# A change to a kernel

A Trainium2 kernel in raw Bass for eight cores. Each change is traced through the code before it is run; then its result is given, and at the end why.

## The inputs

From the reference program:

~~~python
kernel_name = 'mk_xattn_ffn_d1_seqx_r2_94c7ef'
~~~

The reference program's inputs, by name, type and shape, before any split over the cores:

~~~text
x: float32 [16, 224, 512]
ctx_1024: float32 [16, 750, 512]
mask_BxS2_ik0: int32 [16, 750]
L0_xattn_Wq: float32 [512, 512]
L0_xattn_bq: float32 [512]
L0_xattn_Wk: float32 [512, 512]
L0_xattn_bk: float32 [512]
L0_xattn_Wv: float32 [512, 512]
L0_xattn_bv: float32 [512]
L0_xattn_Wo: float32 [512, 512]
L0_xattn_bo: float32 [512]
L0_ffn_w_gate: float32 [2048, 512]
L0_ffn_w_up: float32 [2048, 512]
L0_ffn_w_down: float32 [512, 2048]
~~~

## The kernel

This version passes the check below. Parts that the changes do not touch are left out, as marked.

~~~python
from contextlib import ExitStack, contextmanager
import concourse.bass as bass
from concourse import mybir
ALU = mybir.AluOpType
ACT = mybir.ActivationFunctionType
AX = mybir.AxisListType
F32 = mybir.dt.float32
F32R = mybir.dt.float32r
BF16 = mybir.dt.bfloat16
I16 = mybir.dt.int16
I32 = mybir.dt.int32
CORES = 8
P = 128
BATCH, SQ, SK, H = 16, 224, 750, 512
B = BATCH // CORES
NH, HD = 16, 32
INNER = 2048
# ... lines 18 to 24 stand in the diff
STARTS = [SK - WIN, SK - 2 * WIN, SK - 3 * WIN, 0]
OVERLAP = 4 * WIN - SK
# ... lines 27 to 31 left out
SCALE = HD ** -0.5
MASKED = -(2.0 ** 100)
# ... lines 34 to 39 stand in the diff
FFN_WEIGHTS = ("gate", "up", "down")
HALF = INNER // 2
# ... lines 42 to 47 stand in the diff
def cleared_semaphores(nc, tag):
    taken = []
    def sem(name):
        taken.append(nc.alloc_semaphore(name=tag + name))
        return taken[-1]
# ... lines 53 to 56 left out
class Ternary:
    def __init__(self, nc, c, d, ctx):
        sem = lambda n: ctx.enter_context(nc.semaphore("t_" + n))
# ... lines 60 to 64 left out
        self.done = [[sem(f"done{m}_{k}") for k in range(CHUNKS)] for m in range(3)]
    def raw(self, m, k):
        return self.c["raw"][m % 2][:, k * CF:(k + 1) * CF]
    def load(self, sp, m, k):
        if m == 2:
            sp.wait_ge(self.done[0][k], 1)
# ... lines 71 to 76 left out
    def total_of(self, m):
        return self.c["bank"][6][:, 480 + CHUNKS * m:480 + CHUNKS * (m + 1)]
    def total(self, pe, m):
        pe.wait_ge(self.summed, CHUNKS * (m + 1))
        self.nc.tensor.matmul(self.total_of(m), self.c["ones"][:], self.c["part"][:, m, :], start=True, stop=True,
                              skip_group_check=True).then_inc(self.totalled, 1)
    def mean(self, dve, m):
# ... lines 84 to 87 left out
        nc.vector.tensor_scalar(c["wmean"][:, m:m + 1], c["wsum"][:, m:m + 1], 1.0 / (INNER * H), 1e-5,
                                ALU.mult, ALU.max).then_inc(self.mean_chain, 1)
        dve.wait_ge(self.mean_chain, 2 * m + 2)
        nc.vector.reciprocal(c["winv"][:, m:m + 1], c["wmean"][:, m:m + 1]).then_inc(self.inverted, 1)
    def integers(self, act, m, k):
        act.wait_ge(self.inverted, m + 1)
        self.nc.scalar.activation(self.chunk(m, k).bitcast(I16), self.raw(m, k), ACT.Copy,
                                  scale=self.c["winv"][:, m:m + 1]).then_inc(self.scaled[k], 1)
    def signs(self, dve, m, k):
        dve.wait_ge(self.scaled[k], 1)
        t = self.chunk(m, k)
        self.nc.vector.tensor_scalar(t, t.bitcast(I16), -1.0, 1.0, ALU.max, ALU.min).then_inc(self.done[m][k], 1)
    def ternary(self, dve, m, k):
        t, nth = self.chunk(m, k), CHUNKS * m + k + 1
        dve.wait_ge(self.inverted, m + 1)
        self.nc.vector.tensor_scalar(t.bitcast(I16), self.raw(m, k), self.c["winv"][:, m:m + 1], 1.0,
                                     ALU.mult, ALU.min).then_inc(self.rounded, 1)
        dve.wait_ge(self.rounded, nth)
        self.nc.vector.tensor_scalar(t, t.bitcast(I16), -1.0, None, ALU.max).then_inc(self.done[m][k], 1)
    def ready(self, pe, m):
        for k in range(CHUNKS):
            pe.wait_ge(self.done[m][k], 1)
    def chunk(self, m, k):
        return self.flat(m)[:, k * CF:(k + 1) * CF]
# ... lines 112 to 147 stand in the diff
        self.xq_turned, self.xq_placed = sem("xq_turned"), sem("xq_placed")
        self.gu_ready, self.sl_ready, self.h_ready = sem("gu_ready"), sem("sl_ready"), sem("h_ready")
        self.chain_b, self.hq_ready, self.dq_ready = sem("chain_b"), sem("hq_ready"), sem("dq_ready")
        self.h_scaled = [sem(f"h_scaled{g}") for g in range(2)]
        self.h_rest_placed = sem("h_rest_placed")
        self.h_turned, self.h_placed, self.d_ready, self.y_ready = sem("h_turned"), sem("h_placed"), sem("d_ready"), sem("y_ready")
# ... lines 154 to 192 stand in the diff
            pe.wait_ge(self.xq_placed, t + 1)
        if t == 0 and n == 0:
# ... lines 195 to 274 stand in the diff
        self.nc.vector.drain()
        self.nc.vector.bn_aggr(self.mv[:], self.stats[:]).then_inc(self.chain_a, 1)
        dve.wait_ge(self.chain_a, self.CA * t + 1)
        self.nc.vector.tensor_scalar(self.veps[:], self.mv[:, 1:2], EPS, None, ALU.add).then_inc(self.veps_ready, 1)
    def scaled(self, dve, t):
        dve.wait_ge(self.rstd_ready, t + 1)
        self.nc.vector.tensor_scalar(self.xn, self.x1[t], self.mv[:, 0:1], self.rstd[:], ALU.subtract, ALU.mult).then_inc(self.chain_a, 1)
        dve.wait_ge(self.chain_a, self.CA * t + 2)
        self.nc.vector.tensor_reduce(self.amax[:], self.xn, AX.X, ALU.max, apply_absolute_value=True).then_inc(self.chain_a, 1)
    def quantised(self, dve, t):
        dve.wait_ge(self.tern.mean_chain, 4)
        dve.wait_ge(self.chain_a, self.CA * t + 3)
# ... lines 287 to 293 stand in the diff
        at_least(dve, self.xq_turned, t - 1)
        self.nc.vector.tensor_scalar(self.xq[t % 2].bitcast(I16), self.xn, self.qs[:, 1:2], 127.0, ALU.mult, ALU.min).then_inc(self.xq_scaled, 1)
        dve.wait_ge(self.xq_scaled, t + 1)
# ... lines 297 to 340 stand in the diff
            for t in range(TILES):
                self.biased(pool, t)
        if n == 4:
            self.power(pool, 0)
# ... lines 345 to 351 stand in the diff
        self.power(pool, 3)
# ... lines 353 to 360 left out
    def pe_main(self, pe):
        self.gate_up(pe, 0, 0)
        self.gate_up(pe, 0, 1)
        self.project(pe, 2)
        self.gate_up(pe, 0, 2)
        self.turn_x(pe, 1)
        self.gate_up(pe, 0, 3)
        for t in range(1, TILES):
            self.gate_up(pe, t, 0)
            if t == 1:
# ... lines 371 to 379 stand in the diff
        self.turn_h(pe, TILES - 1, 0)
        self.turn_h(pe, TILES - 1, 1)
        self.down_last(pe)
# ... lines 383 to 389 stand in the diff
        self.silu(act, 0, 1)
        tern.integers(act, 2, 0)
        self.silu(act, 0, 2)
        self.place_x(act, 1)
        tern.integers(act, 2, 1)
        self.silu(act, 0, 3)
        tern.integers(act, 2, 2)
# ... lines 397 to 410 stand in the diff
        self.place_first(act)
        self.place_h(act, TILES - 1, 1)
# ... lines 413 to 425 left out
    def dve_main(self, dve):
        for t in range(TILES):
# ... lines 428 to 453 stand in the diff
            if t == TILES - 1:
# ... lines 455 to 464 left out
class Attention:
    def __init__(self, nc, c, d, ctx):
        sem = lambda n: ctx.enter_context(nc.semaphore("a_" + n))
        self.nc, self.c, self.d = nc, c, d
        bank = c["bank"]
        self.pK, self.pX, self.pQ, self.pV = bank[0:4], bank[4:8], bank[4:8], bank[4:8]
# ... lines 471 to 479 left out
        self.stat_done, self.veps_ready, self.rstd_ready = sem("stat_done"), sem("veps_ready"), sem("rstd_ready")
# ... lines 481 to 503 left out
    def load_x(self, sp, b):
        c, d = self.c, self.d
        at = slice(2 * b * H, 2 * (b + 1) * H)
        sp.dma_start(c["x"][:, at], d["x"][:, at]).then_inc(self.x_loaded[b], 16)
    def load_mask(self, sp, w, loaded):
        sp.wait_ge(self.constant, 7)
        for b in range(B):
            sp.dma_start(self.c["mask_i"][0:P:HD, b, :], self.d["mask"][b:b + 1, STARTS[w]:STARTS[w] + WIN].to_broadcast([P // HD, WIN])).then_inc(loaded, 16)
    def next_loads(self, sp):
# ... lines 513 to 517 left out
        self.load_mask(sp, 0, self.mask_loaded)
# ... lines 519 to 525 stand in the diff
    def pool_constants(self, pool):
        nc, c = self.nc, self.c
        nc.gpsimd.memset(c["ident"][:], 0.0).then_inc(self.constant, 1)
        pool.wait_ge(self.constant, 1)
        nc.gpsimd.affine_select(out=c["ident"][:], in_=c["ident"][:], compare_op=ALU.not_equal, fill=1.0,
                                base=0, pattern=[[-1, P]], channel_multiplier=1).then_inc(self.constant, 1)
        nc.gpsimd.memset(c["half"][:], -0.5).then_inc(self.constant, 1)
# ... lines 533 to 535 left out
        nc.gpsimd.memset(c["mxs"][:], 0.0).then_inc(self.constant, 1)
# ... lines 537 to 543 stand in the diff
                                  accum_out=self.c["early"][:]).then_inc(self.counted, 1)
# ... lines 545 to 548 left out
    def norm(self, dve):
        nc, c = self.nc, self.c
        for j in range(TILES):
            dve.wait_ge(self.x_loaded[j // 2], 16)
            nc.vector.bn_stats(c["stats"][:, j, :], c["x"][:, j * H:(j + 1) * H])
        nc.vector.drain()
        for j in range(TILES):
            ins = nc.vector.bn_aggr(c["mv"][:, j, :], c["stats"][:, j, :])
        ins.then_inc(self.stat_done, 1)
        dve.wait_ge(self.stat_done, 1)
        nc.vector.tensor_scalar(c["veps"][:], c["mv"][:, :, 1], EPS, None, ALU.add).then_inc(self.veps_ready, 1)
        dve.wait_ge(self.constant, 7)
        nc.vector.tensor_copy(c["ident_bf"][:], c["ident"][:]).then_inc(self.ident_bf_done, 1)
# ... lines 562 to 564 left out
        nc.vector.tensor_reduce(c["pick1"][:], c["pick4"][:].rearrange("p (t q) -> p q t", t=PARTS), AX.X, ALU.add).then_inc(self.picked, 1)
# ... lines 566 to 569 left out
            nc.vector.tensor_scalar(c["xhat"][:, j * H:(j + 1) * H], c["x"][:, j * H:(j + 1) * H], c["mv"][:, j, 0:1], c["rstd"][:, j:j + 1],
                                    ALU.subtract, ALU.mult).then_inc(c["normed"], 1)
# ... lines 572 to 591 left out
    def largest(self, dve, i, b, g, mx):
        dve.wait_ge(self.s_ready, i + 1)
        out = mx[:, b, :, 4 * g:4 * g + 4].rearrange("q a j -> q j a")
        self.nc.vector.tensor_reduce(out, self.pS.rearrange("q j (a k) -> q j a k", a=2), AX.X, ALU.max, negate=True).then_inc(self.max_done, 1)
    def parts(self, dve, b, done):
        nc, c = self.nc, self.c
        at_least(dve, self.max_done, done)
        of = c["mx"][:, b].rearrange("q a (g j) -> q a j g", j=4)
        rest = c["mx_rest"][:, b].rearrange("q a (g j) -> q a j g", j=4)
        to = [c["mxs"][:, b].rearrange("q a (j r) -> q a j r", r=HD)[:, :, :, t * QUADS:(t + 1) * QUADS] for t in range(PARTS)]
        nc.vector.tensor_copy(to[0], of).then_inc(self.parted, 1)
        dve.wait_ge(self.parted, 4 * b + 1)
        nc.vector.tensor_tensor(rest, of, to[0], ALU.subtract).then_inc(self.parted, 1)
        nc.vector.tensor_tensor(to[1], of, to[0], ALU.subtract).then_inc(self.parted, 1)
# ... lines 606 to 610 left out
    def normalise(self, dve, n):
# ... lines 612 to 615 left out
        dve.wait_ge(self.inverted, n + 1)
# ... lines 617 to 623 stand in the diff
        for half in range(2):
            of = slice(half * KC // 2, (half + 1) * KC // 2)
            self.nc.scalar.activation(self.c["wq_parts"][0][:, of], self.c["wq"][:, of], ACT.Copy).then_inc(self.wq_high, 1)
    def wq_to_low(self, dve, half):
        dve.wait_ge(self.wq_high, half + 1)
        of = slice(half * KC // 2, (half + 1) * KC // 2)
        self.nc.vector.tensor_tensor(self.c["wq_parts"][1][:, of], self.c["wq"][:, of], self.c["wq_parts"][0][:, of].bitcast(F32),
                                     ALU.subtract).then_inc(self.wq_low, 1)
    def wv_to_high(self, act):
        act.wait_ge(self.wv_loaded, 16)
        self.nc.scalar.activation(self.c["wv_parts"][0], self.c["wv"], ACT.Copy).then_inc(self.wv_high, 1)
# ... lines 635 to 637 left out
    def ctx_to_high(self, act):
        act.wait_ge(self.k_ready, KC)
        self.nc.scalar.activation(self.c["ctx_parts"][0], self.c["ctxT"], ACT.Copy).then_inc(self.ctx_high, 1)
    def ctx_to_low(self, dve):
        dve.wait_ge(self.ctx_high, 1)
        dve.wait_ge(self.k_ready, KC)
# ... lines 644 to 651 stand in the diff
        act.wait_ge(self.bias_loaded, 16)
        self.nc.scalar.activation(self.c["qT"][:, m, :], self.pQ[m][:, 0:TOK], ACT.Identity,
                                  bias=self.c["bias"][:, m:m + 1]).then_inc(self.q_taken, 1)
    def exponentials(self, act, n, half):
# ... lines 656 to 658 left out
        at_least(act, self.o_ready, n - 1)
        self.nc.scalar.activation(self.c["p"][n % 2][:, half], self.pE[:, :, half * SQ:(half + 1) * SQ], ACT.Exp, scale=SCALE,
                                  bias=self.c["mcol"][:, B * b + half:B * b + half + 1]).then_inc(self.p_ready, 1)
    def turn(self, pe, j):
# ... lines 663 to 670 stand in the diff
            pe.wait_ge(self.wq_high, 2)
# ... lines 672 to 674 left out
        for i, (a, b) in enumerate(PRODUCTS):
            for k in range(KC):
                if m == 0 and a == 1 and k % 2 == 0:
                    pe.wait_ge(self.wq_low, k // 2 + 1)
                ins = self.nc.tensor.matmul(self.pQ[m][:, 0:TOK], self.c["wq_parts"][a][:, k, m * P:(m + 1) * P], self.c["xT_parts"][b][:, k, :],
                                            start=(i == 0 and k == 0), stop=(i == 2 and k == KC - 1))
        ins.then_inc(self.q_ready, 1)
    def pe_keys(self, pe, k):
        pe.wait_ge(self.ctx_loaded[k], 16)
        for m in range(KC):
            ins = self.nc.tensor.matmul(self.pK[m][:, 0:KEYS], self.c["wk"][:, k, m * P:(m + 1) * P], self.c["ctxT"][:, k, :],
                                        start=(k == 0), stop=(k == KC - 1))
            if k == KC - 1:
                ins.then_inc(self.k_ready, 1)
    def pe_values(self, pe, j, ks):
# ... lines 690 to 696 left out
        for k in ks:
            for i, (a, b) in enumerate(PRODUCTS):
                ins = self.nc.tensor.matmul(self.pV[j][0:CH, :], self.c["ctx_parts"][a][:, k, j * CH:(j + 1) * CH], self.c["wv_parts"][b][:, k, :],
# ... lines 700 to 702 left out
    def turn_mask(self, pe, written):
        pe.wait_ge(self.mask_ready, written)
        for j in range(2 * B):
            ins = self.nc.tensor.matmul(self.pM[:, j:j + 1], self.c["mbias"][0:1, j // 2, 0, (j % 2) * CH:(j % 2 + 1) * CH],
                                        self.c["ones_bf"][0:1, 0:1], start=True, stop=True, skip_group_check=True)
        ins.then_inc(self.col_ready, 1)
    def scores(self, pe, i, b, g):
# ... lines 710 to 718 left out
        for a in range(2):
            at = b * SQ + a * QT
            for j in range(4):
                ins = self.nc.tensor.matmul(self.pS[:, j, a * WIN:(a + 1) * WIN], c["qT"][rows_of(j), g, at:at + QT],
                                            c["kT"][rows_of(j), g, b * WIN:(b + 1) * WIN], start=False, stop=True, skip_group_check=True)
        ins.then_inc(self.s_ready, 1)
    def turn_maxima(self, pe, b):
# ... lines 726 to 729 left out
        for a in range(2):
            at = b * SQ + a * QT
            ins = self.nc.tensor.transpose(self.pN[:, at:at + QT], self.c["mxs"][:, b, a, :], self.c["ident_bf"][0:QT, 0:QT])
        ins.then_inc(self.nm_turned, 1)
    def turned_scores(self, pe, n):
# ... lines 735 to 740 left out
        for half in range(2):
            at = b * WIN + half * CH
# ... lines 743 to 745 left out
            for j in range(4):
                ins = self.nc.tensor.matmul(self.pE[:, j, half * SQ:(half + 1) * SQ], c["pick"][rows_of(j), g, :],
                                            c["nmT"][rows_of(j), b, :], start=False, stop=True, skip_group_check=True)
        ins.then_inc(self.e_ready, 1)
    def weigh(self, pe, n):
# ... lines 751 to 757 left out
        for half in range(2):
            for j in range(4):
                at = (4 * g + j) * HD
                self.nc.tensor.matmul(out[rows_of(j), 0:SQ], c["v"][:, 2 * b + half, at:at + HD], c["p"][n % 2][:, half, j, :],
                                      start=(half == 0), stop=(half == 1), skip_group_check=True)
        for half in range(2):
            for j in range(4):
                ins = self.nc.tensor.matmul(out[rows_of(j), SQ:2 * SQ], c["ones"][0:CH, 0:HD], c["p"][n % 2][:, half, j, :],
# ... lines 766 to 785 left out
    sem = lambda n: ctx.enter_context(nc.semaphore("f_" + n))
# ... lines 787 to 979 left out
                            nc.vector.tensor_tensor(c["oT"][:, g, b * SQ:(b + 1) * SQ], kept_o[:, 0:SQ], c["rs"][:, n % 2, :], ALU.mult)
# ... lines 981 to 1053 left out
def build(nc, d):
    c = {}
    with ExitStack() as ctx:
        def keep(name, shape, dtype):
            c[name] = ctx.enter_context(nc.sbuf_tensor(name + "_kept", shape, dtype))
            return c[name]
        def under(name, columns):
            with nc.sbuf_tensor(name + "_kept", [P, columns], F32R) as part:
                c[name] = part[:]
        sem = lambda n: ctx.enter_context(nc.semaphore("c_" + n))
# ... lines 1064 to 1070 left out
        keep("half", [P, TILES], F32)
        keep("bias", [P, 2 * KC], F32)
        keep("bo", [P, H], F32)
        keep("bv", [CH, H], F32)
        keep("mask_i", [P, B, WIN], I32)
        keep("mbias", [P, B, 2, WIN], BF16)
# ... lines 1077 to 1086 stand in the diff
        keep("mxs", [QT, B, 2, P], BF16)
        keep("nmT", [P, B, SQ], BF16)
        keep("rs", [P, 2, SQ], F32)
# ... lines 1090 to 1096 stand in the diff
        keep("v", [CH, 2 * B, H], F32)
# ... lines 1098 to 1102 left out
        c["down"] = c["shared"][:, 0:2 * KC * H].bitcast(BF16).rearrange("p (a n) -> p a n", a=IC)
# ... lines 1104 to 1110 stand in the diff
        keep("wv_or_o", [P, KC * H], F32)
        c["wv"] = c["wv_or_o"][:].rearrange("p (c n) -> p c n", c=KC)
        c["oT"] = c["wv_or_o"][:, 0:KC * TOK].rearrange("p (c t) -> p c t", c=KC)
        keep("raw0", [P, FREE], F32)
        under("q_high", KC * (H + TOK))
        keep("raw1", [P, FREE], F32)
        c["raw"] = [c["raw0"][:], c["raw1"][:]]
# ... lines 1118 to 1120 left out
        c["gate"] = keep("gate_bf", [P, KC, INNER], BF16)[:]
# ... lines 1122 to 1129 left out
        c["banks"] = ctx.enter_context(nc.psum_tensor("banks", [P, 8, 512], F32))
# ... lines 1131 to 1133 left out
        def tile(name, shape, dtype):
            return ctx.enter_context(nc.sbuf_tensor("m_" + name, shape, dtype))
# ... lines 1136 to 1154 left out
def kernel(**inputs):
# ... lines 1156 to 1158 left out
    a = {short: np.asarray(inputs[name]) for short, name in _NAMES.items()}
    def by_rows(w):
        return np.ascontiguousarray(w.reshape(-1, P, w.shape[1]).transpose(1, 0, 2).reshape(P, -1))
    shared = {"w" + n: by_rows(a["w" + n]) for n in "qvo"}
    shared.update({n: by_rows(a[n].T) for n in FFN_WEIGHTS})
    shared["bias"] = np.ascontiguousarray(np.concatenate([a["b" + n].reshape(KC, P).T for n in "qk"], axis=1))
    shared.update({n: np.ascontiguousarray(a[n].reshape(1, H)) for n in ("bv", "bo")})
    maps = []
    for core in range(CORES):
# ... lines 1168 to 1174 stand in the diff
    nc = bacc.Bacc("TRN2", target_bir_lowering=False, num_devices=CORES)
    d = {n[3:]: nc.dram_tensor(n, v.shape, mybir.dt.from_np(v.dtype), kind="ExternalInput").ap() for n, v in maps[0].items()}
    d["out"] = nc.dram_tensor("out_0", (TOK, H), F32, kind="ExternalOutput").ap()
    build(nc, d)
    r = run_bass_kernel_spmd(nc, maps, core_ids=list(range(CORES)))
    return np.concatenate([r.results[core]["out_0"].reshape(B, SQ, H) for core in range(CORES)], axis=0)
~~~

## The check

Each version is built for the chip and then run in the instruction-level simulator with its race detector on. The run must end, and the outputs must be finite and agree with the reference within bounds. A version can fail by a data race, a semaphore race, a deadlock, NaN or inf, wrong values, a read of memory that it has not written, or a refusal by the build. The simulator fills memory that was never written with NaN and refuses most reads of bytes that still belong to an earlier tile.

## Change 1, to the kernel above

~~~diff
--- before.py
+++ after.py
@@ -18,7 +18,8 @@
 KC, IC = H // P, INNER // P
 TOK = B * SQ
 QT = SQ // 2
-TILES = TOK // QT
+AT, ROWS = (0, 128, 192, 320), (128, 64, 128, 128)
+TILES, SMALL = len(AT), 1
 WIN = 192
 CH = WIN // 2
 KEYS = B * WIN
@@ -34,6 +35,7 @@
 MAGIC = 12582912.0
 EPS = 1e-5
 NBLK = INNER // 512
+BLOCKS, PIECES, RESULTS, SCALES = (4, 2, 4, 4), (2, 1, 2, 2), (1, 2, 1, 2), (8, 7, 8, 8)
 FREE = INNER * H // P
 CHUNKS = 4
 CF = FREE // CHUNKS
@@ -42,6 +44,8 @@
 def at_least(eng, sem, value):
     if value > 0:
         eng.wait_ge(sem, value)
+def total_of(counts, t):
+    return sum(counts[:t])
 def rows_of(j):
     return slice(j * HD, (j + 1) * HD)
 @contextmanager
@@ -112,36 +116,37 @@
     def flat(self, m):
         return self.c[FFN_WEIGHTS[m]].rearrange("p a n -> p (a n)")
 class Ffn:
-    CA, CB = 7, 8
+    CA = 7
     def __init__(self, nc, c, d, tern, ctx, tile):
         sem = lambda n: ctx.enter_context(nc.semaphore("m_" + n))
         self.nc, self.c, self.d, self.tern, self.att = nc, c, d, tern, None
-        room = c["raw"][1][0:QT]
+        room = c["raw"][1]
         take = lambda at, n: room[:, at:at + n]
         self.h = take(0, INNER)
         self.sl = [take(INNER + i * 512, 512) for i in range(2)]
         self.hq = [take(INNER + 1024 + i * INNER // 2, INNER // 2).bitcast(BF16) for i in range(2)]
         self.y = [take(2 * INNER + 1024 + i * H, H) for i in range(2)]
         at = 2 * INNER + 1024 + 2 * H
-        self.hi = take(at + IC * QT // 2, INNER // 2).bitcast(I16)
-        self.hqT = c["raw"][1][:, at:at + IC * QT // 2].bitcast(BF16).rearrange("p (k t) -> p k t", t=QT)
+        self.hi = take(at + IC * P // 2, INNER // 2).bitcast(I16)
+        self.hqT = take(at, IC * P // 2).bitcast(BF16).rearrange("p (k t) -> p k t", t=P)
         spare = c["late_x"]
-        self.xn = spare[0:QT, 0:H]
-        self.xq = [spare[0:QT, H + i * H // 2:H + (i + 1) * H // 2].bitcast(BF16) for i in range(2)]
-        self.xqT = [spare[:, 2 * H + i * KC * QT // 2:2 * H + (i + 1) * KC * QT // 2].bitcast(BF16)
+        self.xn = spare[:, 0:H]
+        self.xq = [spare[:, H + i * H // 2:H + (i + 1) * H // 2].bitcast(BF16) for i in range(2)]
+        self.xqT = [spare[:, 2 * H + i * KC * P // 2:2 * H + (i + 1) * KC * P // 2].bitcast(BF16)
                     .rearrange("p (c t) -> p c t", c=KC) for i in range(2)]
         self.x1 = [c["x"][:, t * H:(t + 1) * H] for t in range(TILES)]
-        self.unused = tile("unused", [QT, 1], F32)
-        self.stats, self.mv = tile("stats", [QT, 6], F32), tile("mv", [QT, 2], F32)
-        self.veps, self.rstd = tile("veps", [QT, 1], F32), tile("rstd", [QT, 1], F32)
-        self.amax, self.clip, self.qs = tile("amax", [QT, 1], F32), tile("clip", [QT, 1], F32), tile("qs", [QT, 2], F32)
-        self.gu, self.dq = ([tile(f"{n}{t}", [QT, k], F32) for t in range(TILES)] for n, k in (("gu", 2), ("dq", 1)))
-        self.hmax, self.hclip, self.hs = tile("hmax", [QT, NBLK + 1], F32), tile("hclip", [QT, 1], F32), tile("hs", [QT, 2], F32)
+        self.unused = tile("unused", [P, 1], F32)
+        self.stats, self.mv = tile("stats", [P, 6], F32), tile("mv", [P, 2], F32)
+        self.veps, self.rstd = tile("veps", [P, 1], F32), tile("rstd", [P, 1], F32)
+        self.amax, self.clip, self.qs = tile("amax", [P, 1], F32), tile("clip", [P, 1], F32), tile("qs", [P, 2], F32)
+        self.gu, self.dq = ([tile(f"{n}{t}", [P, k], F32) for t in range(TILES)] for n, k in (("gu", 2), ("dq", 1)))
+        self.hmax, self.hclip, self.hs = tile("hmax", [P, NBLK + 1], F32), tile("hclip", [P, 1], F32), tile("hs", [P, 2], F32)
         bank = c["bank"]
         self.pT, self.pX, self.pG, self.pU, self.pD = bank[6], bank[7], bank[0:2], bank[2:4], bank[5]
         self.pH, self.pH0, self.pH1 = (bank[i].bitcast(BF16).rearrange("p (k t) -> p k t", t=P) for i in (4, 6, 7))
-        self.turned_x = self.pT.bitcast(BF16)[:, 0:KC * QT].rearrange("p (c t) -> p c t", c=KC)
-        self.a_ready = sem("a_ready")
+        self.turned_x = self.pT.bitcast(BF16)[:, 0:KC * P].rearrange("p (c t) -> p c t", c=KC)
+        self.swapped = self.pD[:, 0:2]
+        self.a_ready, self.hmax_swapped = sem("a_ready"), sem("hmax_swapped")
         self.x_biased, self.x1_ready, self.chain_a = sem("x_biased"), sem("x1_ready"), sem("chain_a")
         self.veps_ready, self.rstd_ready = sem("veps_ready"), sem("rstd_ready")
         self.xq_scaled, self.xq_ready = sem("xq_scaled"), sem("xq_ready")
@@ -154,39 +159,49 @@
         self.y_stored = [sem(f"y_stored{i}") for i in range(2)]
     def store(self, sp):
         for t in range(TILES - 1):
-            sp.wait_ge(self.y_ready, t + 1)
-            sp.dma_start(self.d["out"][t * QT:(t + 1) * QT, :], self.y[t % 2]).then_inc(self.y_stored[t % 2], 16)
+            sp.wait_ge(self.y_ready, total_of(RESULTS, t + 1))
+            out = self.d["out"][AT[t]:AT[t] + ROWS[t], :]
+            if t != SMALL:
+                sp.dma_start(out, self.y[t % 2]).then_inc(self.y_stored[t % 2], 16)
+            else:
+                for g in range(2):
+                    sp.dma_start(out[:, g * H // 2:(g + 1) * H // 2], self.y[t % 2][64 * g:64 * g + 64, 0:H // 2]).then_inc(self.y_stored[t % 2], 16)
         self.store_last(sp, 0)
     def all_stored(self, sp):
         sp.wait_ge(self.y_stored[0], 16 * TILES // 2)
-        sp.wait_ge(self.y_stored[1], 16 * (TILES // 2 + 1))
+        sp.wait_ge(self.y_stored[1], 16 * TILES)
     def store_last(self, eng, g):
-        eng.wait_ge(self.y_ready, TILES + g)
+        eng.wait_ge(self.y_ready, total_of(RESULTS, TILES - 1) + g + 1)
         at = slice(g * H // 2, (g + 1) * H // 2)
-        eng.dma_start(self.d["out"][(TILES - 1) * QT:TILES * QT, at], self.y[(TILES - 1) % 2][:, at]).then_inc(self.y_stored[1], 16)
+        eng.dma_start(self.d["out"][AT[TILES - 1]:TOK, at], self.y[(TILES - 1) % 2][:, at]).then_inc(self.y_stored[1], 16)
     def biased(self, pool, t):
         pool.wait_ge(self.c["bo_loaded"], 16)
         pool.wait_ge(self.c["normed"], TILES)
-        self.nc.gpsimd.tensor_tensor(self.x1[t], self.x1[t], self.c["bo"][0:QT, :], ALU.add).then_inc(self.x_biased, 1)
+        self.nc.gpsimd.tensor_tensor(self.x1[t], self.x1[t], self.c["bo"][:], ALU.add).then_inc(self.x_biased, 1)
     def power(self, pool, t):
         pool.wait_ge(self.veps_ready, t + 1)
         pool.wait_ge(self.x_biased, TILES)
-        self.nc.gpsimd.tensor_tensor(self.rstd[:], self.veps[:], self.c["half"][0:QT, 0:1], ALU.pow).then_inc(self.rstd_ready, 1)
+        self.nc.gpsimd.tensor_tensor(self.rstd[:], self.veps[:], self.c["half"][:, 0:1], ALU.pow).then_inc(self.rstd_ready, 1)
     def project(self, pe, t):
         pe.wait_ge(self.c["wo_loaded"], 16)
         if self.att:
             pe.wait_ge(self.att["o_taken"], QUADS if t < 2 else UNITS)
         at_least(pe, self.x1_ready, t)
         for k in range(KC):
-            ins = self.nc.tensor.matmul(self.pX[0:QT, :], self.c["oT"][:, k, t * QT:(t + 1) * QT], self.c["wo"][:, k, :],
-                                        start=(k == 0), stop=(k == KC - 1))
+            if t != SMALL:
+                ins = self.nc.tensor.matmul(self.pX, self.c["oT"][:, k, AT[t]:AT[t] + P], self.c["wo"][:, k, :],
+                                            start=(k == 0), stop=(k == KC - 1))
+            else:
+                for g in range(2):
+                    ins = self.nc.tensor.matmul(self.pX[64 * g:64 * g + 64, :], self.c["oT"][:, k, AT[t]:AT[t] + 64], self.c["wo"][:, k, :],
+                                                start=(k == 0), stop=(k == KC - 1), skip_group_check=True)
         ins.then_inc(self.a_ready, 1)
     def turn_x(self, pe, t):
         pe.wait_ge(self.xq_ready, t + 1)
         at_least(pe, self.xq_placed, t)
         pe.wait_ge(self.tern.mean_chain, 5)
         for k in range(KC):
-            ins = self.nc.tensor.transpose(self.turned_x[:, k, :], self.xq[t % 2][:, k * P:(k + 1) * P], self.c["ident_bf"][0:QT, 0:QT])
+            ins = self.nc.tensor.transpose(self.turned_x[:, k, :], self.xq[t % 2][:, k * P:(k + 1) * P], self.c["ident_bf"][:])
         ins.then_inc(self.xq_turned, 1)
     def gate_up(self, pe, t, n):
         if n == 0:
@@ -195,80 +210,101 @@
             self.tern.ready(pe, 1)
             if self.att:
                 pe.wait_ge(self.att["p_ready"], 2 * UNITS)
-        at_least(pe, self.h_ready, NBLK * t + n - 1)
+        at_least(pe, self.h_ready, total_of(BLOCKS, t) + n - 1)
         for pout, w in ((self.pG, self.c["gate"]), (self.pU, self.c["up"])):
             for k in range(KC):
-                ins = self.nc.tensor.matmul(pout[n % 2][0:QT, :], self.xqT[t % 2][:, k, :], w[:, k, n * 512:(n + 1) * 512],
-                                       start=(k == 0), stop=(k == KC - 1))
+                if t != SMALL:
+                    ins = self.nc.tensor.matmul(pout[n % 2], self.xqT[t % 2][:, k, :], w[:, k, n * 512:(n + 1) * 512],
+                                                start=(k == 0), stop=(k == KC - 1))
+                else:
+                    for g in range(2):
+                        at = g * HALF + n * 512
+                        ins = self.nc.tensor.matmul(pout[n % 2][64 * g:64 * g + 64, :], self.xqT[t % 2][:, k, 64 * g:64 * g + 64], w[:, k, at:at + 512],
+                                                    start=(k == 0), stop=(k == KC - 1), skip_group_check=True)
         ins.then_inc(self.gu_ready, 1)
     def hidden_bank(self, t, g):
         return (self.pH, self.pH0)[g if t == TILES - 1 else 0]
     def turn_h(self, pe, t, g):
-        pe.wait_ge(self.hq_ready, 2 * t + g + 1)
+        pe.wait_ge(self.hq_ready, total_of(PIECES, t) + g + 1)
         if g == 0 or t == TILES - 1:
-            at_least(pe, self.h_placed, 2 * t)
+            at_least(pe, self.h_placed, total_of(PIECES, t))
             pe.wait_ge(self.xq_placed, min(t + 1, TILES))
             if t == TILES - 1:
                 pe.wait_ge(self.x1_ready, TILES)
             if self.att:
                 pe.wait_ge(self.att["o_taken"], UNITS)
         else:
-            pe.wait_ge(self.h_placed, 2 * t + 1)
+            pe.wait_ge(self.h_placed, total_of(PIECES, t) + 1)
         for k in range(8):
             at = (8 * g + k) * P
             out = self.pH1 if (t, g) == (TILES - 1, 0) and k >= 4 else self.hidden_bank(t, g)
-            ins = self.nc.tensor.transpose(out[:, k, 0:QT], self.hq[t % 2][:, at:at + P], self.c["ident_bf"][0:QT, 0:QT])
+            ins = self.nc.tensor.transpose(out[:, k, :], self.hq[t % 2][:, at:at + P], self.c["ident_bf"][:])
         ins.then_inc(self.h_turned, 1)
+    def swap_maxima(self, pe):
+        pe.wait_ge(self.chain_b, total_of(SCALES, SMALL) + BLOCKS[SMALL])
+        for g in range(2):
+            ins = self.nc.tensor.matmul(self.swapped[64 * g:64 * g + 64, :], self.c["ident"][:, 64 * (1 - g):64 * (1 - g) + 64], self.hmax[:, 0:2],
+                                        start=True, stop=True, skip_group_check=True)
+        ins.then_inc(self.hmax_swapped, 1)
     def down(self, pe, t):
         if t == 0:
             self.tern.ready(pe, 2)
-        pe.wait_ge(self.h_placed, 2 * t + 2)
-        at_least(pe, self.y_ready, t)
+        pe.wait_ge(self.h_placed, total_of(PIECES, t + 1))
+        at_least(pe, self.y_ready, total_of(RESULTS, t))
+        if t == SMALL - 1:
+            pe.wait_ge(self.chain_b, total_of(SCALES, SMALL) + BLOCKS[SMALL] + 1)
         for k in range(IC):
-            ins = self.nc.tensor.matmul(self.pD[0:QT, :], self.hqT[:, k, :], self.c["down"][:, k, :], start=(k == 0), stop=(k == IC - 1))
+            if t != SMALL:
+                ins = self.nc.tensor.matmul(self.pD, self.hqT[:, k, :], self.c["down"][:, k, :], start=(k == 0), stop=(k == IC - 1))
+            else:
+                half = 64 * (k // 8)
+                for g in range(2):
+                    ins = self.nc.tensor.matmul(self.pD[64 * g:64 * g + 64, 0:H // 2], self.hqT[:, k % 8, half:half + 64],
+                                                self.c["down"][:, k, g * H // 2:(g + 1) * H // 2],
+                                                start=(k == 0), stop=(k == IC - 1), skip_group_check=True)
         ins.then_inc(self.d_ready, 1)
     def down_last(self, pe):
         t = TILES - 1
-        pe.wait_ge(self.y_ready, t)
-        pe.wait_ge(self.h_ready, NBLK * TILES)
+        pe.wait_ge(self.y_ready, total_of(RESULTS, t))
+        pe.wait_ge(self.h_ready, total_of(BLOCKS, TILES))
         for part in range(2):
-            pe.wait_ge(self.h_placed, 2 * t + part + 1)
+            pe.wait_ge(self.h_placed, total_of(PIECES, t) + part + 1)
             pe.wait_ge(self.h_rest_placed, 1)
             for g, out in enumerate((self.pD, self.pG[0])):
                 for k in range(part * IC // 2, (part + 1) * IC // 2):
-                    ins = self.nc.tensor.matmul(out[0:QT, 0:H // 2], self.hqT[:, k, :], self.c["down"][:, k, g * H // 2:(g + 1) * H // 2],
+                    ins = self.nc.tensor.matmul(out[:, 0:H // 2], self.hqT[:, k, :], self.c["down"][:, k, g * H // 2:(g + 1) * H // 2],
                                                 start=(k == 0), stop=(k == IC - 1))
                 if part == 1:
                     ins.then_inc(self.d_ready, 1)
     def place_x(self, act, t):
         act.wait_ge(self.xq_turned, t + 1)
-        at_least(act, self.gu_ready, NBLK * (t - 1))
+        at_least(act, self.gu_ready, total_of(BLOCKS, t - 1) if t else 0)
         self.nc.scalar.activation(self.xqT[t % 2], self.turned_x, ACT.Copy).then_inc(self.xq_placed, 1)
     def silu(self, act, t, n):
-        act.wait_ge(self.gu_ready, NBLK * t + n + 1)
-        at_least(act, self.h_ready, NBLK * t + n - 1)
-        self.nc.scalar.activation(self.sl[n % 2], self.pG[n % 2][0:QT, :], ACT.Silu, scale=self.gu[t][:, 0:1]).then_inc(self.sl_ready, 1)
+        act.wait_ge(self.gu_ready, total_of(BLOCKS, t) + n + 1)
+        at_least(act, self.h_ready, total_of(BLOCKS, t) + n - 1)
+        self.nc.scalar.activation(self.sl[n % 2], self.pG[n % 2], ACT.Silu, scale=self.gu[t][:, 0:1]).then_inc(self.sl_ready, 1)
     def place_h(self, act, t, g):
-        act.wait_ge(self.h_turned, 2 * t + g + 1)
+        act.wait_ge(self.h_turned, total_of(PIECES, t) + g + 1)
         if g == 0:
             at_least(act, self.d_ready, t)
-        self.nc.scalar.activation(self.hqT[:, 8 * g:8 * g + 8, :], self.hidden_bank(t, g)[:, :, 0:QT], ACT.Copy).then_inc(self.h_placed, 1)
+        self.nc.scalar.activation(self.hqT[:, 8 * g:8 * g + 8, :], self.hidden_bank(t, g), ACT.Copy).then_inc(self.h_placed, 1)
     def place_first(self, act):
-        act.wait_ge(self.h_turned, 2 * TILES - 1)
+        act.wait_ge(self.h_turned, total_of(PIECES, TILES - 1) + 1)
         act.wait_ge(self.d_ready, TILES - 1)
-        self.nc.scalar.activation(self.hqT[:, 0:4, :], self.pH[:, 0:4, 0:QT], ACT.Copy).then_inc(self.h_placed, 1)
+        self.nc.scalar.activation(self.hqT[:, 0:4, :], self.pH[:, 0:4, :], ACT.Copy).then_inc(self.h_placed, 1)
     def place_second(self, dve):
-        dve.wait_ge(self.h_turned, 2 * TILES - 1)
+        dve.wait_ge(self.h_turned, total_of(PIECES, TILES - 1) + 1)
         dve.wait_ge(self.d_ready, TILES - 1)
-        self.nc.vector.tensor_copy(self.hqT[:, 4:8, :], self.pH1[:, 4:8, 0:QT]).then_inc(self.h_rest_placed, 1)
+        self.nc.vector.tensor_copy(self.hqT[:, 4:8, :], self.pH1[:, 4:8, :]).then_inc(self.h_rest_placed, 1)
     def scale_h(self, act, t, g):
-        act.wait_ge(self.chain_b, self.CB * t + self.CB)
+        act.wait_ge(self.chain_b, total_of(SCALES, t + 1))
         self.nc.scalar.activation(self.hi[:, g * HALF:(g + 1) * HALF], self.h[:, g * HALF:(g + 1) * HALF], ACT.Copy,
                                   scale=self.hs[:, 1:2]).then_inc(self.h_scaled[g], 1)
     def residual(self, dve, t):
         dve.wait_ge(self.a_ready, t + 1)
         dve.wait_ge(self.x_biased, t + 1)
-        self.nc.vector.tensor_tensor(self.x1[t], self.pX[0:QT, :], self.x1[t], ALU.add).then_inc(self.x1_ready, 1)
+        self.nc.vector.tensor_tensor(self.x1[t], self.pX, self.x1[t], ALU.add).then_inc(self.x1_ready, 1)
     def moments(self, dve, t):
         dve.wait_ge(self.x1_ready, t + 1)
         self.nc.vector.bn_stats(self.stats[:], self.x1[t])
@@ -287,7 +323,7 @@
         self.nc.vector.tensor_scalar(self.clip[:], self.amax[:], 1e-5, None, ALU.max).then_inc(self.chain_a, 1)
         dve.wait_ge(self.chain_a, self.CA * t + 4)
         self.nc.vector.reciprocal(self.qs[:, 0:1], self.clip[:]).then_inc(self.chain_a, 1)
-        self.nc.vector.tensor_scalar(self.gu[t][:], self.c["wmean"][0:QT, 0:2], self.clip[:], 1.0 / 127.0, ALU.mult, ALU.mult).then_inc(self.chain_a, 1)
+        self.nc.vector.tensor_scalar(self.gu[t][:], self.c["wmean"][:, 0:2], self.clip[:], 1.0 / 127.0, ALU.mult, ALU.mult).then_inc(self.chain_a, 1)
         dve.wait_ge(self.chain_a, self.CA * t + 6)
         self.nc.vector.tensor_scalar(self.qs[:, 1:2], self.qs[:, 0:1], 127.0, None, ALU.mult).then_inc(self.chain_a, 1)
         dve.wait_ge(self.chain_a, self.CA * t + 7)
@@ -297,44 +333,60 @@
         self.nc.vector.tensor_copy(self.xq[t % 2], self.xq[t % 2].bitcast(I16)).then_inc(self.xq_ready, 1)
     def gated(self, dve, t, n):
         if n in (0, 2):
-            at_least(dve, self.hq_ready, 2 * t - 1 + n // 2 if t else 0)
-        dve.wait_ge(self.sl_ready, NBLK * t + n + 1)
-        self.nc.vector.tensor_tensor(self.h[:, n * 512:(n + 1) * 512], self.sl[n % 2], self.pU[n % 2][0:QT, :], ALU.mult).then_inc(self.h_ready, 1)
+            at_least(dve, self.hq_ready, min(total_of(PIECES, t - 1) + 1 + n // 2, total_of(PIECES, t)) if t else 0)
+        dve.wait_ge(self.sl_ready, total_of(BLOCKS, t) + n + 1)
+        self.nc.vector.tensor_tensor(self.h[:, n * 512:(n + 1) * 512], self.sl[n % 2], self.pU[n % 2], ALU.mult).then_inc(self.h_ready, 1)
     def largest(self, dve, t, n):
-        dve.wait_ge(self.h_ready, NBLK * t + n + 1)
+        dve.wait_ge(self.h_ready, total_of(BLOCKS, t) + n + 1)
         self.nc.vector.tensor_reduce(self.hmax[:, n:n + 1], self.h[:, n * 512:(n + 1) * 512], AX.X, ALU.max,
                                 apply_absolute_value=True).then_inc(self.chain_b, 1)
+    def largest_of_both(self, dve):
+        dve.wait_ge(self.hmax_swapped, 1)
+        self.nc.vector.tensor_tensor(self.hmax[:, 2:4], self.hmax[:, 0:2], self.swapped, ALU.max).then_inc(self.chain_b, 1)
     def hidden_scale(self, dve, t):
-        done = self.CB * t + NBLK
+        done = total_of(SCALES, t) + BLOCKS[t]
         dve.wait_ge(self.tern.mean_chain, 6)
         dve.wait_ge(self.chain_b, done)
-        self.nc.vector.tensor_reduce(self.hmax[:, NBLK:NBLK + 1], self.hmax[:, 0:NBLK], AX.X, ALU.max).then_inc(self.chain_b, 1)
+        found = self.hmax[:, 0:NBLK]
+        if t == SMALL:
+            found = self.hmax[:, 2:4]
+            done += 1
+            dve.wait_ge(self.chain_b, done)
+        self.nc.vector.tensor_reduce(self.hmax[:, NBLK:NBLK + 1], found, AX.X, ALU.max).then_inc(self.chain_b, 1)
         dve.wait_ge(self.chain_b, done + 1)
         self.nc.vector.tensor_scalar(self.hclip[:], self.hmax[:, NBLK:NBLK + 1], self.gu[t][:, 1:2], 1e-5, ALU.mult, ALU.max).then_inc(self.chain_b, 1)
         dve.wait_ge(self.chain_b, done + 2)
         self.nc.vector.reciprocal(self.hs[:, 0:1], self.hclip[:]).then_inc(self.chain_b, 1)
-        self.nc.vector.tensor_scalar(self.dq[t][:], self.hclip[:], self.c["wmean"][0:QT, 2:3], 1.0 / 127.0, ALU.mult, ALU.mult).then_inc(self.dq_ready, 1)
+        self.nc.vector.tensor_scalar(self.dq[t][:], self.hclip[:], self.c["wmean"][:, 2:3], 1.0 / 127.0, ALU.mult, ALU.mult).then_inc(self.dq_ready, 1)
         dve.wait_ge(self.chain_b, done + 3)
         self.nc.vector.tensor_scalar(self.hs[:, 1:2], self.hs[:, 0:1], self.gu[t][:, 1:2], 127.0, ALU.mult, ALU.mult).then_inc(self.chain_b, 1)
     def quantised_h(self, dve, t, g):
-        dve.wait_ge(self.h_scaled[g], t + 1)
-        at_least(dve, self.h_turned, 2 * (t - 2) + g + 1)
+        dve.wait_ge(self.h_scaled[g], t + 1 if g == 0 or t < SMALL else t)
+        if t >= 2 and g < PIECES[t - 2]:
+            dve.wait_ge(self.h_turned, total_of(PIECES, t - 2) + g + 1)
         at = slice(g * HALF, (g + 1) * HALF)
         self.nc.vector.tensor_scalar(self.hq[t % 2][:, at], self.hi[:, at], 127.0, None, ALU.min).then_inc(self.hq_ready, 1)
     def result(self, dve, t):
         dve.wait_ge(self.d_ready, t + 1)
         dve.wait_ge(self.dq_ready, t + 1)
         at_least(dve, self.y_stored[t % 2], 16 * (t // 2))
-        self.nc.vector.scalar_tensor_tensor(out=self.y[t % 2], in0=self.pD[0:QT, :], scalar=self.dq[t][:], in1=self.x1[t],
-                                       op0=ALU.mult, op1=ALU.add).then_inc(self.y_ready, 1)
+        if t != SMALL:
+            self.nc.vector.scalar_tensor_tensor(out=self.y[t % 2], in0=self.pD, scalar=self.dq[t][:], in1=self.x1[t],
+                                                op0=ALU.mult, op1=ALU.add).then_inc(self.y_ready, 1)
+        else:
+            for g in range(2):
+                of = slice(64 * g, 64 * g + 64)
+                self.nc.vector.scalar_tensor_tensor(out=self.y[t % 2][of, 0:H // 2], in0=self.pD[of, 0:H // 2], scalar=self.dq[t][of, :],
+                                                    in1=self.x1[t][of, g * H // 2:(g + 1) * H // 2],
+                                                    op0=ALU.mult, op1=ALU.add).then_inc(self.y_ready, 1)
     def result_last(self, dve, g):
         t = TILES - 1
         dve.wait_ge(self.d_ready, TILES + g)
         dve.wait_ge(self.dq_ready, TILES)
-        dve.wait_ge(self.y_stored[1], 16 * (TILES // 2 - 1))
+        dve.wait_ge(self.y_stored[1], 16 * RESULTS[SMALL])
         at = slice(g * H // 2, (g + 1) * H // 2)
         out = (self.pD, self.pG[0])[g]
-        self.nc.vector.scalar_tensor_tensor(out=self.y[t % 2][:, at], in0=out[0:QT, 0:H // 2], scalar=self.dq[t][:], in1=self.x1[t][:, at],
+        self.nc.vector.scalar_tensor_tensor(out=self.y[t % 2][:, at], in0=out[:, 0:H // 2], scalar=self.dq[t][:], in1=self.x1[t][:, at],
                                             op0=ALU.mult, op1=ALU.add).then_inc(self.y_ready, 1)
     def pool_early(self, pool, n):
         if n == 0:
@@ -345,7 +397,7 @@
         if n == 5:
             self.power(pool, 1)
     def scale_last(self, dve):
-        dve.wait_ge(self.chain_b, self.CB * TILES)
+        dve.wait_ge(self.chain_b, total_of(SCALES, TILES))
         self.nc.vector.tensor_scalar(self.hi[:, HALF:], self.h[:, HALF:], self.hs[:, 1:2], 127.0, ALU.mult, ALU.min).then_inc(self.h_scaled[1], 1)
     def pool_main(self, pool):
         self.power(pool, 2)
@@ -371,9 +423,14 @@
                 self.project(pe, 3)
             self.gate_up(pe, t, 1)
             self.turn_h(pe, t - 1, 0)
-            self.gate_up(pe, t, 2)
-            self.turn_h(pe, t - 1, 1)
-            self.gate_up(pe, t, 3)
+            if t == SMALL:
+                self.turn_h(pe, t - 1, 1)
+                self.swap_maxima(pe)
+            else:
+                self.gate_up(pe, t, 2)
+                if t - 1 != SMALL:
+                    self.turn_h(pe, t - 1, 1)
+                self.gate_up(pe, t, 3)
             if t < TILES - 1:
                 self.turn_x(pe, t + 1)
             self.down(pe, t - 1)
@@ -383,7 +440,7 @@
     def act_early(self, act, n):
         if n == 7:
             self.place_x(act, 0)
-            self.nc.scalar.activation(self.unused[:], self.c["half"][0:QT, 0:1], ACT.Silu)
+            self.nc.scalar.activation(self.unused[:], self.c["half"][:, 0:1], ACT.Silu)
     def act_main(self, act):
         tern = self.tern
         self.silu(act, 0, 0)
@@ -397,14 +454,18 @@
         self.scale_h(act, 0, 0)
         for t in range(1, TILES):
             self.silu(act, t, 0)
-            self.scale_h(act, t - 1, 1)
+            if t - 1 != SMALL:
+                self.scale_h(act, t - 1, 1)
             self.silu(act, t, 1)
             self.place_h(act, t - 1, 0)
-            if t == 1:
+            if t == SMALL:
+                self.place_h(act, t - 1, 1)
                 tern.integers(act, 2, 3)
-            self.silu(act, t, 2)
-            self.place_h(act, t - 1, 1)
-            self.silu(act, t, 3)
+            else:
+                self.silu(act, t, 2)
+                if t - 1 != SMALL:
+                    self.place_h(act, t - 1, 1)
+                self.silu(act, t, 3)
             if t < TILES - 1:
                 self.place_x(act, t + 1)
             self.scale_h(act, t, 0)
@@ -428,26 +489,30 @@
             self.gated(dve, t, 0)
             if t == 0:
                 self.quantised(dve, 1)
-            else:
+            elif t - 1 != SMALL:
                 self.quantised_h(dve, t - 1, 1)
             self.gated(dve, t, 1)
             self.largest(dve, t, 0)
             self.largest(dve, t, 1)
             if t == 1:
                 self.tern.signs(dve, 2, 3)
+            if t == SMALL:
+                self.largest_of_both(dve)
             if t in (1, 2):
                 self.quantised(dve, t + 1)
             if t > 1:
                 self.result(dve, t - 2)
-            self.gated(dve, t, 2)
-            self.largest(dve, t, 2)
+            if t != SMALL:
+                self.gated(dve, t, 2)
+                self.largest(dve, t, 2)
             if t == 0:
                 self.tern.signs(dve, 2, 0)
             if t < 2:
                 self.residual(dve, t + 2)
                 self.moments(dve, t + 2)
-            self.gated(dve, t, 3)
-            self.largest(dve, t, 3)
+            if t != SMALL:
+                self.gated(dve, t, 3)
+                self.largest(dve, t, 3)
             self.hidden_scale(dve, t)
             if t < 2:
                 self.scaled(dve, t + 2)
@@ -519,7 +584,7 @@
         sp.dma_start(c["bv"][:], d["bv"].to_broadcast([CH, H])).then_inc(self.bv_loaded, 16)
         sp.dma_start(c["wv"], d["wv"].rearrange("p (c n) -> p c n", c=KC)).then_inc(self.wv_loaded, 16)
     def load_bo(self, sp):
-        sp.dma_start(self.c["bo"][0:QT, :], self.d["bo"].to_broadcast([QT, H])).then_inc(self.c["bo_loaded"], 16)
+        sp.dma_start(self.c["bo"][:], self.d["bo"].to_broadcast([P, H])).then_inc(self.c["bo_loaded"], 16)
     def late_loads(self, sp):
         c, d = self.c, self.d
         sp.dma_start(c["wo"][:], d["wo"].rearrange("p (c n) -> p c n", c=KC)).then_inc(c["wo_loaded"], 16)
@@ -537,7 +602,7 @@
     def pool_power(self, pool):
         pool.wait_ge(self.constant, 7)
         pool.wait_ge(self.veps_ready, 1)
-        self.nc.gpsimd.tensor_tensor(self.c["rstd"][:], self.c["veps"][:], self.c["half"][0:QT, 0:TILES], ALU.pow).then_inc(self.rstd_ready, 1)
+        self.nc.gpsimd.tensor_tensor(self.c["rstd"][:], self.c["veps"][:], self.c["half"][:], ALU.pow).then_inc(self.rstd_ready, 1)
     def count(self, act):
         act.wait_ge(self.row_loaded, 16)
         self.nc.scalar.activation(self.c["scrap_row"], self.c["mask_row"].rearrange("a (b k) -> a b k", b=B)[:, :, 0:STARTS[0]], ACT.Abs,
@@ -617,7 +682,7 @@
         nc.vector.tensor_tensor(c["oT"][:, g, b * SQ:(b + 1) * SQ], self.pO[n % 2][:, 0:SQ], c["rs"][:, n % 2, :], ALU.mult).then_inc(self.o_taken, 1)
     def place_x(self, act, j):
         act.wait_ge(self.turned, j + 1)
-        self.nc.scalar.activation(self.c["xT_parts"][0][:, :, j * QT:(j + 1) * QT], self.pX[j][:, 0:KC * QT].rearrange("p (c t) -> p c t", c=KC),
+        self.nc.scalar.activation(self.c["xT_parts"][0][:, :, AT[j]:AT[j] + ROWS[j]], self.pX[j][:, 0:KC * ROWS[j]].rearrange("p (c t) -> p c t", c=KC),
                                   ACT.Copy).then_inc(self.placed, 1)
     def wq_to_high(self, act):
         act.wait_ge(self.wq_loaded, 16)
@@ -644,8 +709,8 @@
         self.nc.vector.tensor_tensor(self.c["ctx_parts"][1], self.c["ctxT"], self.c["ctx_parts"][0].bitcast(F32), ALU.subtract).then_inc(self.ctx_low, 1)
     def x_low(self, dve, j):
         dve.wait_ge(self.placed, j + 1)
-        at = slice(j * QT, (j + 1) * QT)
-        self.nc.vector.tensor_tensor(self.c["xT_parts"][1][:, :, at], self.pX[j][:, 0:KC * QT].rearrange("p (c t) -> p c t", c=KC),
+        at = slice(AT[j], AT[j] + ROWS[j])
+        self.nc.vector.tensor_tensor(self.c["xT_parts"][1][:, :, at], self.pX[j][:, 0:KC * ROWS[j]].rearrange("p (c t) -> p c t", c=KC),
                                      self.c["xT_parts"][0][:, :, at].bitcast(F32), ALU.subtract).then_inc(self.xT_low, 1)
     def queries(self, act, m):
         act.wait_ge(self.q_ready, m + 1)
@@ -663,8 +728,8 @@
         pe.wait_ge(self.constant, 7)
         pe.wait_ge(self.c["normed"], j + 1)
         for k in range(KC):
-            ins = self.nc.tensor.transpose(self.pX[j][:, k * QT:(k + 1) * QT], self.c["xhat"][:, j * H + k * P:j * H + (k + 1) * P],
-                                           self.c["ident"][0:QT, 0:QT])
+            ins = self.nc.tensor.transpose(self.pX[j][:, k * ROWS[j]:(k + 1) * ROWS[j]], self.c["xhat"][0:ROWS[j], j * H + k * P:j * H + (k + 1) * P],
+                                           self.c["ident"][0:ROWS[j], 0:ROWS[j]])
         ins.then_inc(self.turned, 1)
     def pe_queries(self, pe, m):
         if m == 0:
@@ -1077,10 +1142,10 @@
         keep("mcol", [CH, 2 * B], F32)
         keep("flag", [1, 1], I32)
         keep("early", [1, 1], F32)
-        keep("stats", [QT, TILES, 6], F32)
-        keep("mv", [QT, TILES, 2], F32)
-        keep("veps", [QT, TILES], F32)
-        keep("rstd", [QT, TILES], F32)
+        keep("stats", [P, TILES, 6], F32)
+        keep("mv", [P, TILES, 2], F32)
+        keep("veps", [P, TILES], F32)
+        keep("rstd", [P, TILES], F32)
         keep("mx", [QT, B, 2, NH], F32)
         keep("mx_now", [QT, B, 2, NH], F32)
         keep("mx_rest", [QT, B, 2, NH], F32)
@@ -1090,7 +1155,7 @@
         for name in ("wsum", "wmean", "winv"):
             keep(name, [P, 3], F32)
         keep("part", [P, 3, CHUNKS], F32)
-        keep("x", [QT, TILES * H], F32)
+        keep("x", [P, TILES * H], F32)
         keep("wo", [P, KC, H], F32)
         keep("qT", [P, KC, TOK], F32)
         keep("kT", [P, KC, KEYS], F32)
@@ -1104,7 +1169,7 @@
         c["late_x"] = c["shared"][:, 2 * KC * H:]
         under("turning_low", TILES * H + KC * TOK)
         keep("turning", [P, TILES * H + KC * TOK], F32)
-        c["xhat"] = c["turning"][0:QT, 0:TILES * H]
+        c["xhat"] = c["turning"][:, 0:TILES * H]
         c["xT"] = c["turning"][:, TILES * H:].rearrange("p (c t) -> p c t", c=KC)
         c["p"] = [c["turning"][0:CH, i * 8 * SQ:(i + 1) * 8 * SQ].rearrange("k (a j t) -> k a j t", a=2, j=4) for i in range(2)]
         under("wv_low", KC * H)
@@ -1168,7 +1233,8 @@
         rows = slice(core * B, (core + 1) * B)
         ctx = a["ctx"][rows]
         windows = np.stack([ctx[:, s:s + WIN].transpose(2, 0, 1).reshape(H, KEYS) for s in STARTS])
-        x = a["x"][rows].reshape(TILES, QT, H).transpose(1, 0, 2).reshape(QT, TILES * H)
+        tokens = a["x"][rows].reshape(TOK, H)
+        x = np.concatenate([np.resize(tokens[at:at + n], (P, H)) for at, n in zip(AT, ROWS)], axis=1)
         kc = np.concatenate([a["wk"].reshape(KC, P, H), windows[0].reshape(KC, P, KEYS)], axis=2)
         maps.append({"in_x": np.ascontiguousarray(x), "in_ctx": np.ascontiguousarray(windows), "in_kc": np.ascontiguousarray(kc),
                      "in_mask": np.ascontiguousarray(a["mask"][rows]), **{"in_" + n: v for n, v in shared.items()}})
~~~

### Trace

1. Diff in order.
- Constants: `AT`=(0,128,192,320), `ROWS`=(128,64,128,128), TILES 4, `SMALL`=1; BLOCKS (4,2,4,4), PIECES (2,1,2,2), RESULTS (1,2,1,2), SCALES (8,7,8,8).
- Ffn buffers widen from 112 to 128 partitions; `hqT`, `hi`, `xqT` move; `swapped` is bank 5, columns 0:2; new semaphore `hmax_swapped`.
- `store`, `result`, `result_last`: y_ready and y_stored counts change, and tile 1 is stored as two DMAs.
- `project`, `gate_up`, `down`: tile 1 runs as two 64-partition column tiles.
- `turn_h`, `place_*`, `silu`, `gated`, `scale_h`, `quantised_h`: thresholds become prefix sums.
- `swap_maxima` and `largest_of_both` are new; `hidden_scale` reads hmax 2:4 for tile 1.
- The main loops drop blocks 2 and 3 and the second piece of tile 1.
- Attention `turn`, `place_x`, `x_low`, the SBUF shapes, `bo` and the host `x` are resized.

2. Shapes and bytes. In `room`, at = 4096+1024+1024 = 6144. `hqT` takes 16·128/2 = 1024 columns, to 7168, and `hi` takes 1024, to 8192. FREE = 2048·512/128 = 8192, so it fits exactly. `xqT` ends at 1024+512 = 1536 in `late_x`, where it ended at 1472 before. The width of `shared` is in left-out lines, so that is not judged. The kept tensors grow in partitions only, not in bytes per partition.

3. Are the 16 newly used partitions written before they are read? The host builds x with `np.resize(tokens[at:at+n], (P, H))`, so tile 1 holds its 64 tokens twice; `load_x` moves every row. `bo` is loaded with `to_broadcast([P, H])`. `half` is memset over [P, TILES]. `ident_bf` is copied whole. `wmean` already had P rows. Nothing is read unwritten here.

4. Attention transposes. Tile 1 uses `xhat[0:64]` and `ident[0:64,0:64]` and fills 256 columns of `pX[1]`; the others fill 512 fp32, one bank. `place_x` and `x_low` write xT at 0:128, 128:192, 192:320 and 320:448, which covers TOK. For `project`, QUADS is enough for t<2 because tokens 0..191 lie inside batch 0 (224). Tile 2 crosses into batch 1 and waits for UNITS. Closed.

5. Arithmetic of tile 1. `gate_up` group g puts hidden columns g·1024+n·512 into partitions 64g..64g+63. After `turn_h`, `hqT[:, k, r]` is hidden chunk k for r<64 and chunk 8+k for r≥64. `down` reads `hqT[:, k % 8, half:half + 64]` with half = 64·(k//8) against `down[:, k]`: k=0 takes chunk 0, k=7 chunk 7, k=8 the upper half of slot 0, which is chunk 8, k=15 chunk 15. The output's column half g is in partitions 64g, and `result` adds `x1` columns g·256 there. The store sends those rows to out rows 128:192. All agree.

6. Do the two groups open in one bank clear each other? PSUM's page (the Trainium skill) limits a first matmul's clearing to the bank times the quadrants written. Groups 0:64 and 64:128 share no quadrant, so the interleaved `start` flags are safe. Concerning operand legality, the 64-partition outputs start at partitions 0 and 64, and `weigh` already places fp32 outputs at column offsets.

7. The swap. `ident[:, 64(1-g):…]` transposed times `hmax[:, 0:2]` gives partition 64g+m the maxima of partition 64(1-g)+m. `largest_of_both` takes one PSUM and one SBUF input, which VectorE allows, and writes hmax 2:4. `hidden_scale` reduces 2:4, so both halves get the same token maximum. The matmul is fp32 times one.

8. chain_b by hand. Tile 0 ends at 8. The two `largest` calls bring it to 10; swap waits for 8+2 = 10. `largest_of_both` waits for `hmax_swapped` 1 and makes 11. `hidden_scale(1)`: done = 10, then 11; reduce 12, clip 13, reciprocal 14, hs 15. SCALES total 15, then 23, then 31. `scale_h(1,0)` waits for 15, `scale_last` for 31. Consistent.

9. Bank 5 hazard: could `down(0)` overwrite `swapped` before VectorE reads it? `down` at t=0 waits for chain_b 11, reached only by the completion of `largest_of_both`. Earlier attention users of bank 5 precede `turn_h(0,0)`, which waits for o_taken UNITS. The later write to hmax by `largest(2,0)` follows VectorE's wait on `hmax_swapped`, so TensorE's read is finished.

10. Deadlock at t=1. TensorE: gate_up(1,0), project(3), gate_up(1,1), turn_h(0,0), turn_h(0,1), swap, turn_x(2), down(0). ScalarE: silu(1,0), scale_h(0,1), silu(1,1), place_h(0,0), place_h(0,1), integers(2,3), place_x(2). VectorE: gated, quantised_h(0,1), gated, two largest, signs(2,3), largest_of_both, quantised(2). project(3) needs x1_ready 3, from residual(2) at t=0. turn_h(0,1) needs hq_ready 2 and h_placed 1; both come from steps that need only gate_up(1,1) and turn_h(0,0). signs needs integers(2,3), which needs turn_h(0,1), earlier than the swap. turn_x(2) needs quantised(2), after `largest_of_both`. No cycle.

11. t=2 and t=3. h_ready totals are 4, 6, 10, 14; gate_up(2,0) waits for 5, the last user of bank 0, and parity holds since two blocks were used. hq_ready: gated(2,0) waits for min(3,3), gated(2,2) for min(4,3)=3, gated(3,2) for 5. The upper half of h was last read by scale_h(0,1), covered by 2. h_placed: 1, 2 | 3 | 4, 5 | 6, 7; `down` waits for 2, 3, 5 and `down_last` for 6 and 7. h_scaled[1] has three increments; waits are 1, 2, 3. hq[1]'s upper half is first written at t=3, so its missing wait guards nothing.
VectorE's tail of each trip is left out; the old wait of gated(1,0) on hq_ready 1 places quantised_h(t,0) before the next trip.

12. Stores. y_ready goes 1, 3, 4, 5, 6; `store` waits for 1, 3, 4 and `store_last` for 5 and 6. y_stored[1] gets 32 from tile 1 and 32 from the last tile. The first `result_last` waits for 32 when no later DMA on that semaphore can have started, so only full completion meets that wait. The final waits are 32 and 64.

13. The remaining worry: two results on partitions 0:64 and 64:128. Each has one PSUM and one SBUF tensor, with scalar, input and output starting on the same partition, so no two SBUF tensor inputs lie in different quadrants. `total_of` as a global does not clash with `Ternary.total_of`, reached through self. `CB` is gone and no printed line still uses it.

14. Weighing: no fault was found. The riskiest new access is the bank 5 maxima swap, closed by `pe.wait_ge(self.chain_b, total_of(SCALES, SMALL) + BLOCKS[SMALL] + 1)`. The residual risk is the unseen width of `late_x` and left-out lines. The forecast is a pass.

Verdict before the run: it passes the check (chance of passing: 86 in 100).

### Result

The version passed the check. It also gave the right result on a Trainium2 chip.

## Why change 1 passed

A near version failed with a data race:

~~~text
PsumBankConflict: PSUM bank conflict (core 0): DVE READ(banks) and the earlier PE WRITE(banks) both use PSUM bank 6, partitions 0-31, and nothing orders them: the earlier instruction is PE instruction #605 and engine DVE is only synchronized with PE instructions through #601.
Prior Instruction I-1558 :  PE Matmult out=[dt.bfloat16@banks_set+6528:[[8192, 128], [1, 128]]] in=[dt.bfloat16@ident_bf_kept_set:[[128, 128], [1, 128]], dt.bfloat16@shared_kept_set+9600:[[11264, 128], [1, 128]]] start_tensor_calc=True stop_tensor_calc=True is_transpose=True tile_size=(128, 128) tile_position=(0, 0)  update:S[m_xq_turned]++1
[cut]
~~~

From that version to this one:

~~~diff
--- before.py
+++ after.py
@@ -146,5 +146,5 @@
         self.pH, self.pH0, self.pH1 = (bank[i].bitcast(BF16).rearrange("p (k t) -> p k t", t=P) for i in (4, 6, 7))
         self.turned_x = self.pT.bitcast(BF16)[:, 0:KC * P].rearrange("p (c t) -> p c t", c=KC)
-        self.swapped = self.pT[:, 496:498]
+        self.swapped = self.pD[:, 0:2]
         self.a_ready, self.hmax_swapped = sem("a_ready"), sem("hmax_swapped")
         self.x_biased, self.x1_ready, self.chain_a = sem("x_biased"), sem("x1_ready"), sem("chain_a")
@@ -252,4 +252,6 @@
         pe.wait_ge(self.h_placed, total_of(PIECES, t + 1))
         at_least(pe, self.y_ready, total_of(RESULTS, t))
+        if t == SMALL - 1:
+            pe.wait_ge(self.chain_b, total_of(SCALES, SMALL) + BLOCKS[SMALL] + 1)
         for k in range(IC):
             if t != SMALL:
@@ -339,4 +341,7 @@
         self.nc.vector.tensor_reduce(self.hmax[:, n:n + 1], self.h[:, n * 512:(n + 1) * 512], AX.X, ALU.max,
                                 apply_absolute_value=True).then_inc(self.chain_b, 1)
+    def largest_of_both(self, dve):
+        dve.wait_ge(self.hmax_swapped, 1)
+        self.nc.vector.tensor_tensor(self.hmax[:, 2:4], self.hmax[:, 0:2], self.swapped, ALU.max).then_inc(self.chain_b, 1)
     def hidden_scale(self, dve, t):
         done = total_of(SCALES, t) + BLOCKS[t]
@@ -345,7 +350,5 @@
         found = self.hmax[:, 0:NBLK]
         if t == SMALL:
-            dve.wait_ge(self.hmax_swapped, 1)
             found = self.hmax[:, 2:4]
-            self.nc.vector.tensor_tensor(found, self.hmax[:, 0:2], self.swapped, ALU.max).then_inc(self.chain_b, 1)
             done += 1
             dve.wait_ge(self.chain_b, done)
@@ -494,4 +497,6 @@
             if t == 1:
                 self.tern.signs(dve, 2, 3)
+            if t == SMALL:
+                self.largest_of_both(dve)
             if t in (1, 2):
                 self.quantised(dve, t + 1)
~~~

Tile 1's exchanged maxima are easiest to break: TensorE writes them, VectorE reads them, and TensorE then reuses PSUM.

The near version had `self.swapped = self.pT[:, 496:498]`, in bank 6, where `turn_x` puts its transposes. It read them inside `hidden_scale`, after `quantised(2)` had released `turn_x(2)`. The message names PE #605, which updates `m_xq_turned`, and says DVE is synchronized only through #601. The DVE instruction is cut; it is likely that `tensor_tensor`, and #601 likely the last swap matmul, with four transposes after it. The columns do not overlap (transposes fill fp32 columns 0 to 255), but the Trainium skill's PSUM page forbids two engines on one bank and quadrant at once whatever the columns. The message enforces the same rule.

This version uses `self.swapped = self.pD[:, 0:2]`, in bank 5, which `turn_x` never touches. The next TensorE writer there is `down(0)`, held by `pe.wait_ge(self.chain_b, total_of(SCALES, SMALL) + BLOCKS[SMALL] + 1)`, that is 8+2+1 = 11. Only `largest_of_both` supplies count 11, on completing the read. That call now precedes `quantised(2)`. Bank 5 without the wait is not run.

The trace in hindsight. The forecast was right. Step 9 decided it: it asked who writes bank 5 next and closed that with count 11; step 8 derived the count. Step 1 is false in "`hqT`, `hi`, `xqT` move": `hqT` starts at column 6144 before and after, and only its length grows from 896 to 1024. Of `xqT`, the first buffer also stays, at column 1024; only the second moves, from 1248 to 1280.

The other counts recompute. Step 2 left the width of `late_x` open; the near version's message gives a row of 11264 bf16, or 5632 fp32, for `shared`, so `late_x` has 1536 columns, just what is needed. Step 11's placing of `quantised_h(t,0)` rested on left-out lines, as did step 4's order of attention units; the pass is consistent with both.

To carry over. When a small cross-engine result is parked in a PSUM bank, find the next writer of that bank on each quadrant, even at other columns, and check that it is ordered after the read, for instance by a wait for a count that the read itself raises.
